# A change to a kernel

A Trainium2 kernel in raw Bass. Each change is traced through the code before it is run; then its result is given, and at the end why.

## The inputs

From the reference program:

~~~python
kernel_name = 'mk_macaron_d2_jaxref_r8_249a4c'
~~~

The reference program's inputs, by name, type and shape:

~~~text
L0_attn_x: float32 [2, 1024, 128]
L0_attn_W_qkv: float32 [384, 128]
L0_attn_W_out: float32 [128, 128]
L0_attn_b_out: float32 [128]
L0_ffn_Wqkv: float32 [6, 128, 3072]
L0_ffn_q_scale: float32 [6, 64]
L0_ffn_k_scale: float32 [6, 64]
L0_ffn_Wo: float32 [6, 1024, 128]
L0_ffn_ln_g: float32 [6, 128]
L0_ffn_ln_b: float32 [6, 128]
L0_ffn_W1: float32 [6, 128, 682]
L0_ffn_b1: float32 [6, 682]
L0_ffn_W2: float32 [6, 341, 128]
L0_ffn_b2: float32 [6, 128]
L1_attn_w_q: float32 [128, 128]
L1_attn_w_k: float32 [128, 128]
L1_attn_w_v: float32 [128, 128]
L1_attn_w_o: float32 [128, 128]
L1_attn_b_o: float32 [128]
L1_attn_ln_g: float32 [128]
L1_attn_ln_b: float32 [128]
L1_ffn_w_router: float32 [8, 128]
L1_ffn_w_fc: float32 [8, 64, 128]
L1_ffn_w_proj: float32 [8, 128, 64]
~~~

## The kernel

This version passes the check below. Parts that the changes do not touch are left out, as marked.

~~~python
from contextlib import ExitStack
import concourse.bass as bass
from concourse import mybir
ALU = mybir.AluOpType
ACT = mybir.ActivationFunctionType
AX = mybir.AxisListType
F32 = mybir.dt.float32
F32R = mybir.dt.float32r
BF16 = mybir.dt.bfloat16
I32 = mybir.dt.int32
P = 128
D = 128
HALF = D // 2
BATCH = 2
SEQ = 1024
TPB = SEQ // P
TILES = BATCH * TPB
DEPTH = 6
HEADS = 16
DH = 64
RH = DH // 2
WIN = 32
# ... lines 23 to 28 left out
SLOTS = 20
NEG = -1e35
LN_EPS = 1e-5
LIN_EPS = 1e-6
PAIRS = HEADS // 2
# ... lines 34 to 38 left out
DK = D // H2
GQ = 4
NKB = SEQ // P
def slot(t):
    return t + 1 + (t >> 3)
# ... lines 44 to 49 left out
class Counts:
# ... lines 51 to 64 left out
    def mixed(self, s):
        return self.macaron * (NT + 7) + s - FIRST_STEP + 1
def build(nc, x_in, W, const, maskc, out):
    with ExitStack() as ctx:
# ... lines 69 to 71 left out
        def sem(name):
            if name not in sems:
                sems[name] = ctx.enter_context(nc.semaphore(name))
            return sems[name]
        psum = ctx.enter_context(nc.psum_tensor("psum", [P, 8, 512], F32))
        bank = [psum[:, i, :] for i in range(8)]
        X = sb("X", [P, SLOTS, D])
        Y = sb("Y", [P, TILES, D])
        ident = sb("ident", [P, P])
# ... lines 81 to 97 left out
        sq = sb("sq", [P, 2, 2, HEADS, RH])
        turn1 = sb("turn1", [P, 2, 2, HEADS, RH])
        turn2 = sb("turn2", [P, 2, 2, HEADS, RH])
# ... lines 101 to 104 left out
        qT = sb("qT", [P, PAIRS, P])
        kT = sb("kT", [P, 2, PAIRS, P])
# ... lines 107 to 115 left out
        aT = sb("aT", [P, PAIRS, P])
# ... lines 117 to 123 left out
        def flat(buf):
            names = "abcde"[0:len(buf.shape) - 1]
            return buf if len(names) == 1 else buf.rearrange("p %s -> p (%s)" % (" ".join(names), " ".join(names)))
# ... lines 127 to 133 left out
        mva = sb("mva", [P, TILES + 2, 2])
        rstda = sb("rstda", [P, TILES])
        wT = sb("wT", [P, 16, P])
        wrT = sb("wrT", [P, NE])
        bias = sb("bias", [P, D])
        at_bias = w1[0][:, 0:3 * D].rearrange("p (a f) -> p a f", f=D)
        kvT = sb("kvT", [P, D])
        mixk = sb("mixk", [P, D + 1])
        ones = sb("ones", [P, 1])
        warm = sb("warm", [P, 2])
        zden = sb("zden", [P, 4, 2])
# ... lines 145 to 164 left out
        def bc(ap, n):
            return ap.unsqueeze(2).broadcast_to([ap.shape[0], ap.shape[1], n])
        def sync_program(sp):
            ld = sem("const_loaded")
            sp.dma_start(ident[:, :], const[:, 0:128]).then_inc(ld, 16)
            sp.dma_start(rope[:, :, :, :].rearrange("p a t d -> p (a t d)"),
                         const[:, 384:384 + 4 * TPB * DH]).then_inc(ld, 16)
            xv = x_in.rearrange("b (s p) f -> p (b s) f", p=P)
            sp.dma_start(X[:, 1:TPB + 1, :], xv[:, 0:TPB, :]).then_inc(ld, 16)
            sp.dma_start(X[:, TPB + 2:2 * TPB + 2, :], xv[:, TPB:, :]).then_inc(ld, 16)
# ... lines 175 to 183 left out
            sp.dma_start(bias[:, :], W["L0_attn_b_out"].partition_broadcast(P)).then_inc(ld, 16)
# ... lines 185 to 188 left out
            sp.dma_start(quarter, const[:, 384 + 4 * TPB * DH:384 + 4 * TPB * DH + P]).then_inc(ld, 16)
# ... lines 190 to 211 left out
            sp.dma_start(ov[:, 0:TPB, :], X[:, 1:TPB + 1, :]).then_inc(sem("stored"), 16)
            sp.dma_start(ov[:, TPB:, :], X[:, TPB + 2:2 * TPB + 2, :]).then_inc(sem("stored"), 16)
            sp.wait_ge(sem("stored"), 32)
        def shift_tile(sp, at, n):
            y, z = Y[:, n % TILES, HALF:D], zs[:, n % 2, :]
# ... lines 217 to 220 left out
            row = zero_row if n % TPB == 0 else Y[P - 1:P, n % TILES - 1, HALF:D]
# ... lines 222 to 233 left out
        zero_row = const[1:2, 384 + 4 * TPB * DH:384 + 4 * TPB * DH + HALF]
# ... lines 235 to 238 left out
        def load_attention_slice(sp, layer, j):
# ... lines 240 to 243 left out
            elif j == WSLICES:
# ... lines 245 to 260 left out
        def load_unit_weights(sp, layer):
# ... lines 262 to 266 left out
            sp.dma_start(lng[:, i:i + 1], W["ln_g"][of, :].unsqueeze(1)).then_inc(s, 16)
            sp.dma_start(lnb[:, i:i + 1], W["ln_b"][of, :].unsqueeze(1)).then_inc(s, 16)
            for h in range(2):
                for j, (c0, m) in enumerate(FC):
                    sp.dma_start(b1[0:m, i, 3 * h + j:3 * h + j + 1],
                                 W["b1"][of, h * DI + c0:h * DI + c0 + m].unsqueeze(1)).then_inc(s, 16)
        S_BANK, PT_BANK = (0, 1), (0, 1)
        QK_BANK, V_BANK, GATE_BANK, UP_BANK = (2, 3, 4, 2), (3, 4), (2, 3, 4), (2, 3, 4)
# ... lines 275 to 278 left out
        def starts_batch(n):
            return n % TPB == 0
# ... lines 281 to 286 left out
        def two_blocks(block, back):
            rows, cols = list(block.ap)
            return bass.AP(block.tensor, block.offset, [rows, [back, 2], cols])
        def macaron_pe(pe, c):
            at = Counts(c)
            part, mixed = at.part, at.mixed
# ... lines 293 to 297 left out
            def project_qk(n, q):
# ... lines 299 to 302 left out
                pe.matmul(bank[b][:, :], xT[:, n // TPB % 2, bass.ts(n % TPB, P)],
# ... lines 304 to 306 left out
            def project_v(n, i):
                b = V_BANK[i]
                refill(b, ("v_kept", part(n, "v_kept", i)))
                t0 = P * (n % TPB) + 64 * i
                wv = wqkv[n // TILES % 2][:, 2 * INNER:3 * INNER].rearrange("p (h e d) -> p h e d", e=2, d=DH)
                for e in range(2):
                    mm = pe.matmul(bank[b][DH * e:DH * e + DH, :], xT[:, n // TPB % 2, t0:t0 + 64], wv[:, :, e, :],
                                   start=True, stop=True, skip_group_check=True)
                mm.then_inc(sem("v_projected"), 1)
            def turn_qk(n, i):
# ... lines 317 to 320 left out
                for j in range(4):
                    p = 4 * (i % 2) + j
                    mm = pe.transpose(bank[b][:, P * j:P * j + P], qkr[:, w, P * p:P * p + P], ident[:, :])
                mm.then_inc(sem("qk_turned"), 1)
            def scores(n):
# ... lines 326 to 328 left out
                for e in range(0 if n else 2):
                    pe.matmul(bank[S_BANK[e]][:, :].rearrange("p (h k) -> p h k", h=PAIRS), identb[:, :],
                              mask[:, :].unsqueeze(1).broadcast_to([P, PAIRS, NWIN]),
                              start=True, stop=False, skip_group_check=True)
                for p in range(PAIRS):
                    for w in range(BLK):
                        for e in range(2):
                            r0 = DH * e
                            out = bank[S_BANK[e]][WIN * w:WIN * w + WIN, NWIN * p:NWIN * p + NWIN]
                            q = qT[r0:r0 + DH, p, WIN * w:WIN * w + WIN]
                            k = kT[r0:r0 + DH, n % 2, p, :]
                            if w % 2:
                                keys = k[:, WIN * (w - 1):WIN * (w + 1)]
                            elif w == 0 and starts_batch(n):
                                out, keys = out[:, 0:WIN], k[:, 0:WIN]
                            else:
                                back = -WIN if w else (1 - 2 * (n % 2)) * PAIRS * P + P - WIN
                                keys = two_blocks(k[:, WIN * w:WIN * w + WIN], back)
                            mm = pe.matmul(out, q, keys, start=False, stop=True, skip_group_check=True)
# ... lines 348 to 361 left out
            def turn_p(n, i):
# ... lines 363 to 365 left out
                for j in range(4):
                    p = 4 * i + j
                    mm = pe.matmul(bank[b][:, P * j:P * j + P], prob[:, P * p:P * p + P], ident[:, :], start=(j == 0),
                                   stop=True, is_transpose=True, skip_group_check=True)
                mm.then_inc(sem("p_turned"), 1)
            def project_out(n):
                refill(WO_BANK, ("attn_added", part(n, "attn_added")))
                pe.wait_ge(sem("aT_kept"), part(n, "aT_kept", 1))
                for p in range(PAIRS):
                    mm = pe.matmul(bank[WO_BANK][:, 0:D], aT[:, p, :], wo[n // TILES % 2][:, p, :], start=(p == 0),
# ... lines 376 to 407 left out
            def step(s):
# ... lines 409 to 444 left out
                if on(x) or on(z):
# ... lines 446 to 452 left out
                    if on(x):
                        if x >= TILES:
                            pe.wait_ge(sem("unit_added"), at.group((x - TILES) // 4, "unit_added"))
                        mm = pe.transpose(bank[b][:, 0:P], Y[:, x % TILES, :], ident[:, :])
                    if on(z):
                        pe.wait_ge(sem("unit_normed"), part(z, "unit_normed"))
                        mm = pe.transpose(bank[b][:, ZN_AT:ZN_AT + P], zn[:, :], ident[:, :])
                    mm.then_inc(sem("mixed"), 1)
# ... lines 461 to 464 left out
        def four(b):
            return bank[b][:, :].rearrange("p (a b) -> p a b", a=4)
        def macaron_act(act, c):
            at = Counts(c)
            part, mixed = at.part, at.mixed
            def square(n, q):
# ... lines 471 to 473 left out
                act.activation(sq[:, q // 2, q % 2, :, :], bank[QK_BANK[q]][:, :].rearrange("p (h d) -> p h d", d=RH),
                               ACT.Square).then_inc(sem("squared"), 1)
            def keep_qk(n, i):
# ... lines 477 to 480 left out
                dst = qT[:, h0:h0 + 4, :] if i < 2 else kT[:, n % 2, h0:h0 + 4, :]
                act.activation(dst, four(TURN_BANK[i]), ACT.Copy).then_inc(sem("qk_kept"), 1)
            def keep_v(n, i):
                act.wait_ge(sem("v_projected"), part(n, "v_projected", i))
                act.activation(V[n % 3][:, i, :, :], bank[V_BANK[i]][:, :].rearrange("p (h d) -> p h d", d=DH),
                               ACT.Copy).then_inc(sem("v_kept"), 1)
            def feed_forward(s):
                g = gate_group(s)
                if g is not None:
                    lay = (DEPTH * c + g // 4) % 2
                    for i, (c0, m) in enumerate(FC):
                        act.wait_ge(sem("unit_gate"), at.group(g, "unit_gate", i))
                        act.activation(gel[0:m, i, :], bank[GATE_BANK[i]][0:m, :], ACT.Gelu,
                                       bias=b1[0:m, lay, 3 + i:4 + i]).then_inc(sem("gelu"), 1)
                    if s < NT:
                        act.activation(warm[:, g % 2:g % 2 + 1], ones[:, :], ACT.Exp).then_inc(sem("exp_table"), 1)
                        act.wait_ge(sem("exp_table"), (NG - 2) * c + g + 1)
            def step(s):
# ... lines 499 to 511 left out
                if on(z):
                    act.wait_ge(sem("unit_offset"), part(z, "unit_offset"))
                    if on(z - 1):
                        act.wait_ge(sem("mixed"), mixed(s - 1))
                    act.activation(zn[:, 0:HALF], Y[:, z % TILES, 0:HALF], ACT.Identity, bias=off[:, :],
                                   scale=rn[:, 32:33])
                    act.activation(zn[:, HALF:D], zs[:, z % 2, :], ACT.Identity, bias=off[:, :],
                                   scale=rn[:, 32:33]).then_inc(sem("unit_normed"), 1)
                if on(o):
                    act.wait_ge(sem("attended"), part(o, "attended"))
                    for i in range(2):
                        act.activation(aT[:, 4 * i:4 * i + 4, :], four(OUT_BANK[i]), ACT.Copy).then_inc(
# ... lines 524 to 532 left out
                if on(t):
                    for i in range(2):
                        act.wait_ge(sem("p_turned"), part(t, "p_turned", i))
                        act.activation(pT[:, 4 * i:4 * i + 4, :], four(PT_BANK[i]), ACT.Copy).then_inc(
                            sem("pT_kept"), 1)
                if on(t) and on(t + 1):
                    act.wait_ge(sem("pT_kept"), part(t, "pT_kept", 1))
                    both = psum[:, S_BANK[0]:S_BANK[0] + 2, :].rearrange("p a b -> p (a b)")
                    act.activation(both.rearrange("p (h k) -> p h k", k=NWIN),
                                   maskf[:, int(starts_batch(t + 1)), :].unsqueeze(1).broadcast_to([P, HEADS, NWIN]),
                                   ACT.Copy).then_inc(sem("masked"), 1)
                if on(x) or on(z):
                    act.wait_ge(sem("mixed"), mixed(s))
                if on(x):
                    c0 = P * (x % TPB)
                    act.activation(xT[0:HALF, x // TPB % 2, c0:c0 + P], bank[MIX_BANK][0:HALF, 0:P], ACT.Copy)
                    act.activation(xT[HALF:D, x // TPB % 2, c0 + 1:c0 + P + 1], bank[MIX_BANK][HALF:D, 0:P],
                                   ACT.Copy).then_inc(sem("xT_kept"), 1)
                if on(z):
# ... lines 552 to 555 left out
                    act.activation(xnT[:, z // 4 % 2, P * (z % 4):P * (z % 4) + P], bank[MIX_BANK][:, ZN_AT:ZN_AT + P],
                                   ACT.Identity, bias=lnb[:, lay:lay + 1], scale=lng[:, lay:lay + 1]).then_inc(
# ... lines 558 to 562 left out
        def macaron_dve(dve, c):
            at = Counts(c)
            part, mixed = at.part, at.mixed
            def rotate(n, q):
# ... lines 567 to 572 left out
                src = bank[QK_BANK[q]][:, :].rearrange("p (h d) -> p h d", d=RH)
                for tr in range(2):
                    dst = (turn1[:, w, a, :, :], turn2[:, w, 1 - a, :, :])[tr]
                    i = a ^ tr
                    tab = ropes[n % 2][:, 2 * w + tr, RH * i:RH * i + RH]
                    e = dve.tensor_tensor(dst, src, tab.unsqueeze(1).broadcast_to([P, HEADS, RH]), ALU.mult)
                e.then_inc(sem("turned"), 1)
            def rsqrt(s):
                n0 = NEWTON * (at.step(s) - 1)
                dve.tensor_tensor(rt[:, :], rn[:, :], rn[:, :], ALU.mult).then_inc(sem("newton"), 1)
                dve.wait_ge(sem("newton"), n0 + 1)
                dve.scalar_tensor_tensor(rt[:, :], rt[:, :], -0.5, ss[:, :], ALU.mult, ALU.mult).then_inc(
                    sem("newton"), 1)
                dve.wait_ge(sem("newton"), n0 + 2)
                dve.scalar_tensor_tensor(rn[:, :], rt[:, :], 1.5, rn[:, :], ALU.add, ALU.mult).then_inc(
                    sem("newton"), 1)
                dve.wait_ge(sem("newton"), n0 + 3)
                dve.tensor_tensor(rt[:, :], rn[:, :], rn[:, :], ALU.mult).then_inc(sem("newton"), 1)
                dve.wait_ge(sem("newton"), n0 + 4)
                dve.tensor_tensor(rt[:, :], rt[:, :], ss[:, :], ALU.mult).then_inc(sem("newton"), 1)
                dve.wait_ge(sem("newton"), n0 + 5)
                dve.scalar_tensor_tensor(rt[:, :], rt[:, :], -10.0 / 3.0, rt[:, :], ALU.add, ALU.mult).then_inc(
                    sem("newton"), 1)
                dve.wait_ge(sem("newton"), n0 + 6)
                dve.scalar_tensor_tensor(rn[:, :], rt[:, :], 5.0, rn[:, :], ALU.add, ALU.mult).then_inc(
                    sem("rnorm"), 1)
            def lengths(n, w):
                dve.wait_ge(sem("squared"), part(n, "squared", 2 * w + 1))
                dve.tensor_reduce(ss[:, 16 * w:16 * w + 16], sq[:, w, :, :, :].rearrange("p a h d -> p h a d"),
                                  AX.XY, ALU.add).then_inc(sem("summed"), 1)
            def feed_forward(s):
                g = up_group(s)
                if g is not None:
                    lay = (DEPTH * c + g // 4) % 2
                    for i, (c0, m) in enumerate(FC):
                        dve.wait_ge(sem("unit_up"), at.group(g, "unit_up", i))
                        dve.wait_ge(sem("gelu"), at.group(g, "gelu", i))
                        dve.scalar_tensor_tensor(gT[0:m, i, :], bank[UP_BANK[i]][0:m, :], b1[0:m, lay, i:i + 1],
                                                 gel[0:m, i, :], ALU.add, ALU.mult).then_inc(sem("gated"), 1)
                g = out_group(s)
                if g is not None:
                    dve.wait_ge(sem("unit_out"), at.group(g, "unit_out"))
                    y4 = Y[:, 4 * (g % 4):4 * (g % 4) + 4, :]
                    dve.tensor_tensor(y4, four(UNIT_BANK), y4, ALU.add).then_inc(sem("unit_added"), 1)
                    if g >= NG - 4:
                        dve.wait_ge(sem("unit_added"), at.group(g, "unit_added"))
                        t0 = 4 * (g % 4)
                        xs = X[:, slot(t0):slot(t0) + 4, :]
                        dve.scalar_tensor_tensor(xs, y4, 0.5, xs, ALU.mult, ALU.add).then_inc(sem("x_updated"), 1)
                        dve.wait_ge(sem("x_updated"), 4 * c + g % 4 + 1)
                        tile_stats(dve, range(t0, t0 + 4))
            def step(s):
# ... lines 625 to 627 left out
                if on(t):
                    dve.wait_ge(sem("scores"), part(t, "scores"))
                    both = psum[:, S_BANK[0]:S_BANK[0] + 2, :].rearrange("p a b -> p (a b)")
                    dve.tensor_reduce(nmax[:, :], both.rearrange("p (h k) -> p h k", k=NWIN), AX.X, ALU.max,
# ... lines 632 to 635 left out
                    dve.tensor_tensor(prob[:, :].rearrange("p (h e k) -> p e h k", e=2, k=NWIN),
                                      both.rearrange("p (e h k) -> p e h k", e=2, k=NWIN),
                                      nmax[:, :].rearrange("p (e h) -> p e h", e=2).unsqueeze(3).broadcast_to(
                                          [P, 2, PAIRS, NWIN]), ALU.add).then_inc(sem("centred"), 1)
# ... lines 640 to 650 left out
                if on(t):
                    dve.wait_ge(sem("exp_done"), part(t, "exp_done"))
                    dve.tensor_reduce(den[:, :], prob[:, :].rearrange("p (h k) -> p h k", k=NWIN), AX.X,
                                      ALU.add).then_inc(sem("totals"), 1)
# ... lines 655 to 662 left out
                if on(v):
                    dve.wait_ge(sem("unit_moments"), part(v, "unit_moments"))
                    dve.tensor_scalar(ss[:, 32:33], mv[:, 1:2], LN_EPS, 64.0 / 9.0, ALU.add, ALU.mult).then_inc(
# ... lines 666 to 678 left out
                dve.tensor_scalar(rn[:, :].bitcast(I32), ss[:, :].bitcast(I32), -0.5, MAGIC, ALU.mult,
                                  ALU.add).then_inc(sem("guessed"), 1)
                dve.wait_ge(sem("guessed"), at.step(s))
                rsqrt(s)
                if on(o):
                    dve.wait_ge(sem("attn_out"), part(o, "attn_out"))
                    dve.tensor_tensor(Y[:, o % TILES, :], bank[WO_BANK][:, 0:D], Y[:, o % TILES, :],
                                      ALU.add).then_inc(sem("attn_added"), 1)
# ... lines 687 to 690 left out
        def macaron_pool(pool, c):
            at = Counts(c)
            part, mixed = at.part, at.mixed
            def scale(n, w):
# ... lines 695 to 698 left out
                pool.tensor_tensor(qkr[:, w, :].rearrange("p (h a d) -> p a h d", a=2, d=RH), turn1[:, w, :, :, :],
                                   r.unsqueeze(1).unsqueeze(3).broadcast_to([P, 2, HEADS, RH]),
                                   ALU.mult).then_inc(sem("qk_rotated"), 1)
            def scale_ropes(n):
# ... lines 703 to 707 left out
                pool.tensor_tensor(ropes[n % 2][:, :, :], rope[:, :, n % TPB, :], qks[:, layer % 2, :, :],
                                   ALU.mult).then_inc(sem("ropes_scaled"), 1)
            def add(n, w):
                pool.wait_ge(sem("turned"), part(n, "turned", 2 * w + 1))
                t1 = turn1[:, w, :, :, :].rearrange("p a h d -> p (a h d)")
                pool.tensor_tensor(t1, t1, turn2[:, w, :, :, :].rearrange("p a h d -> p (a h d)"), ALU.add).then_inc(
                    sem("added"), 1)
            def step(s):
# ... lines 716 to 720 left out
                if on(t):
                    pool.wait_ge(sem("inverted"), part(t, "inverted"))
                    pv = prob[:, :].rearrange("p (h k) -> p h k", k=NWIN)
                    pool.tensor_tensor(pv, pv, bc(rden[:, :], NWIN), ALU.mult).then_inc(sem("normalised"), 1)
                if on(u):
                    add(u, 0)
                    add(u, 1)
                if on(v):
# ... lines 729 to 731 left out
                    pool.tensor_scalar(off[:, :], mv[:, 0:1], rn[:, 32:33], -1.0, ALU.mult, ALU.mult).then_inc(
# ... lines 733 to 737 left out
        def tile_stats(dve, tiles):
            for t in tiles:
                dve.bn_stats(stt[:, t, :], X[:, slot(t), :]).then_inc(sem("x_stats"), 1)
        def stats_dve(dve, n, tiles):
            tile_stats(dve, tiles)
            dve.wait_ge(sem("x_stats"), TILES * n)
            for t in range(TILES):
                dve.bn_aggr(mva[:, t, :], stt[:, t, :]).then_inc(sem("x_moments"), 1)
        def stats_pool(pool, n):
            pool.wait_ge(sem("x_moments"), TILES * n)
            pool.tensor_tensor(rstda[:, :], mva[:, 0:TILES, 1], eps[:, :], ALU.add).then_inc(sem("x_var"), 1)
            pool.wait_ge(sem("x_var"), n)
            pool.tensor_tensor(rstda[:, :], rstda[:, :], half[:, 0:TILES], ALU.pow).then_inc(sem("x_rstd"), 1)
        def norm_dve(dve, n):
            dve.wait_ge(sem("x_rstd"), n)
            for t in range(TILES):
                dve.tensor_scalar(Y[:, t, :], X[:, slot(t), :], mva[:, t, 0:1], rstda[:, t:t + 1], ALU.subtract,
                                  ALU.mult)
        def norm_tiles_dve(dve, out8, batch, done):
            for i in range(TPB):
                t = TPB * batch + i
                dve.tensor_scalar(out8[:, i, :], X[:, bass.ds((TPB + 1) * batch + 1 + i, 1), :].rearrange(
                    "p a f -> p (a f)"),
                    mva[:, bass.ds(t, 1), 0:1].rearrange("p a b -> p (a b)"), rstda[:, bass.ds(t, 1)],
                    ALU.subtract, ALU.mult).then_inc(sem(done), 1)
        stage8 = aT
        yT8 = qT
        def turn8_pe(pe, name, n8, n):
            for h in range(2):
                pe.wait_ge(sem(name + "_normed"), n8)
                for i in range(4):
                    mm = pe.transpose(bank[h][:, P * i:P * i + P], stage8[:, 4 * h + i, :], ident[:, :])
                mm.then_inc(sem(name + "_turned%d" % h), 1)
        def turn8_act(act, name, n):
            for h in range(2):
                act.wait_ge(sem(name + "_turned%d" % h), n)
                act.activation(yT8[:, 4 * h:4 * h + 4, :], bank[h][:, :].rearrange("p (a b) -> p a b", a=4),
# ... lines 775 to 853 stand in the diff
        ex_h2 = [flat(buf[:, :, :, :, :]).rearrange("p (m t) -> p m t", m=4) for buf in (turn1, sq)]
        ex_g2 = [flat(turn2[:, :, :, :, :]).rearrange("p (m t) -> p m t", m=4),
                 flat(qkr[:, :, :]).rearrange("p (m t) -> p m t", m=4)]
        EG = TILES // 4
        def experts_pe(pe, c):
            def route(j):
                n = EG * c + j + 1
                pe.wait_ge(sem("ex_normed"), 4 * n)
                for i in range(4):
                    mm = pe.transpose(bank[0][:, P * i:P * i + P], ex_y[n % 2][:, i, :], ident[:, :])
                mm.then_inc(sem("ex_turned"), 1)
                pe.wait_ge(sem("ex_yT"), n)
                for i in range(4):
                    mm = pe.matmul(bank[1][:, NE * i:NE * i + NE], ex_yT[n % 2][:, i, :], wrT[:, :], start=True,
                                   stop=True)
                mm.then_inc(sem("ex_logits"), 1)
            def widen(j, m):
                n = EG * c + j + 1
                k = 4 * (n - 1) + m
                if k >= 2:
                    pe.wait_ge(sem("ex_leaky"), k - 1)
                pe.matmul(bank[3 + m % 2][:, :], wT[:, 8 + m, :], ex_yT[n % 2].rearrange("p a b -> p (a b)"),
                          start=True, stop=True).then_inc(sem("ex_fc"), 1)
            def choose(j):
                n = EG * c + j + 1
                pe.wait_ge(sem("ex_onehot"), n)
                for i in range(4):
                    mm = pe.transpose(bank[2][0:NE, P * i:P * i + P], onehot[:, i, :], ident[:, :])
# ... lines 882 to 890 left out
            def narrow(j):
# ... lines 892 to 894 left out
                for m in range(4):
                    pe.wait_ge(sem("ex_gated"), 4 * (n - 1) + m + 1)
                    for i in range(4):
                        mm = pe.matmul(bank[7][:, P * i:P * i + P], ex_g2[n % 2][:, m, P * i:P * i + P],
                                       wT[:, 12 + m, :], start=(m == 0 and i == 0), stop=(m == 3),
# ... lines 900 to 916 left out
        def experts_act(act, c):
            def keep(j):
                n = EG * c + j + 1
                act.wait_ge(sem("ex_turned"), n)
                act.activation(ex_yT[n % 2], bank[0][:, :].rearrange("p (a b) -> p a b", a=4), ACT.Copy).then_inc(
                    sem("ex_yT"), 1)
            def halve(j, m):
# ... lines 924 to 928 left out
                act.activation(ex_l[:, m, :], bank[3 + m % 2][:, :], ACT.Copy, scale=0.5).then_inc(
# ... lines 930 to 940 left out
            keep(0)
            square(0)
            for j in range(EG):
                n = EG * c + j + 1
                if j + 1 < EG:
                    keep(j + 1)
# ... lines 947 to 949 left out
                act.activation(onehotT[:, :, :], bank[2][0:NE, :].rearrange("p (a b) -> p a b", a=4),
                               ACT.Copy).then_inc(sem("ex_onehotT"), 1)
                if j + 1 < EG:
                    square(j + 1)
        def experts_dve(dve, c):
            def norm(j):
                n = EG * c + j + 1
                if n > 2:
                    dve.wait_ge(sem("ex_turned"), n - 2)
                for i in range(4):
                    t = 4 * j + i
                    dve.tensor_scalar(ex_y[n % 2][:, i, :], X[:, slot(t), :], mva[:, t, 0:1], rstda[:, t:t + 1],
                                      ALU.subtract, ALU.mult).then_inc(sem("ex_normed"), 1)
            def rank(j):
# ... lines 964 to 969 left out
                dve.tensor_reduce(lmax[:, :], logits, AX.X, ALU.max).then_inc(sem("ex_lmax"), 1)
# ... lines 971 to 974 left out
                dve.tensor_tensor(cand[:, :, :], cand[:, :, :],
                                  erank[:, :].unsqueeze(1).broadcast_to([P, 4, NE]), ALU.mult).then_inc(
                    sem("ex_ranked"), 1)
                dve.wait_ge(sem("ex_ranked"), n)
                dve.tensor_reduce(lmax[:, :], cand[:, :, :], AX.X, ALU.max).then_inc(sem("ex_first"), 1)
# ... lines 980 to 988 left out
            def gate(j, m):
# ... lines 990 to 995 left out
                dve.tensor_tensor(ex_g2[n % 2][:, m, :], bank[5 + m % 2][:, :], ex_h2[n % 2][:, m, :],
                                  ALU.mult).then_inc(sem("ex_gated"), 1)
            norm(0)
            norm(1)
# ... lines 1000 to 1002 left out
            for j in range(EG):
# ... lines 1004 to 1013 left out
                if j + 2 < EG:
                    norm(j + 2)
                dve.wait_ge(sem("ex_out"), n)
                xs = X[:, slot(4 * j):slot(4 * j) + 4, :]
                dve.scalar_tensor_tensor(xs, bank[7][:, :].rearrange("p (a b) -> p a b", a=4), 0.5, xs,
                                         ALU.mult, ALU.add).then_inc(sem("ex_added"), 1)
        GROUPS, SECTIONS = BATCH * H2 // GQ, 2 * BATCH * H2 // GQ
# ... lines 1021 to 1023 left out
        at_yT = flat(kT[:, :, :, :])
        at_v = flat(scratch[:, :, :])[:, 0:BATCH * NKB * H2 * (DK + 1)].rearrange(
            "p (k h c) -> p k h c", h=H2, c=DK + 1)
        at_pT = [buf[:, j, :] for buf in (flat(b[:, :, :, :, :]).rearrange("p (j q) -> p j q", j=4)
                                          for b in (turn1, turn2, sq)) for j in range(4)]
        at_raw = qkr
        at_low = [flat(V[2][:, :, :, :]), flat(aT[:, :, :])]
        at_max = flat(gel[:, :, :])[:, 0:2 * 512].rearrange("p (s q) -> p s q", s=2)
        at_oT = [gT[:, 0, :], gT[:, 1, :]]
        at_o = wqkv[1][:, 0:TILES * D].rearrange("p (t f) -> p t f", f=D)
        at_all = flat(rope[:, :, :, :])
        at_res = flat(turn1[:, :, :, :, :]).rearrange("p (t f) -> p t f", f=D)
        at_w = flat(qT[:, :, :])
        hi = [flat(V[i][:, :, :, :]).bitcast(F32R) for i in range(2)]
# ... lines 1038 to 1072 left out
        def attention2_pe(pe):
# ... lines 1074 to 1078 left out
            for i in range(4):
                pe.wait_ge(sem("at_normed"), 4 * i + 4)
                for j in range(4):
                    mm = pe.transpose(bank[i][:, P * j:P * j + P], Y[:, 4 * i + j, :], ident[:, :])
                mm.then_inc(sem("at_turned"), 1)
            for i in range(4):
# ... lines 1085 to 1087 left out
                for j in range(4):
                    t = 4 * i + j
                    mm = pe.matmul(bank[RING[i % 3]][:, P * j:P * j + P], at_yT[:, P * t:P * t + P], wT[:, 6, :],
# ... lines 1091 to 1111 left out
            def turn_max(i):
# ... lines 1113 to 1115 left out
                for j in range(4):
                    mm = pe.transpose(bank[r][:, P * j:P * j + P], at_max[:, i % 2, P * j:P * j + P], ident[:, :])
# ... lines 1118 to 1140 left out
            def turn_out(i):
# ... lines 1142 to 1144 left out
                for j in range(4):
                    mm = pe.transpose(bank[r][:, P * j:P * j + P], at_oT[i % 2][:, P * j:P * j + P], ident[:, :])
# ... lines 1147 to 1164 left out
            for i in range(4):
                for j in range(4):
                    mm = pe.transpose(bank[i][:, P * j:P * j + P], at_o[:, 4 * i + j, :], ident[:, :])
                mm.then_inc(sem("at_all_turned"), 1)
            for i in range(4):
                pe.wait_ge(sem("at_all_kept"), i + 1)
                for j in range(4):
                    t = 4 * i + j
                    mm = pe.matmul(bank[4 + i][:, P * j:P * j + P], at_all[:, P * t:P * t + P], wT[:, 7, :],
                                   start=True, stop=True)
                mm.then_inc(sem("at_out"), 1)
        def attention2_act(act):
            for i in range(4):
                act.wait_ge(sem("at_turned"), i + 1)
                act.activation(at_yT[:, 512 * i:512 * i + 512], bank[i][:, :], ACT.Copy).then_inc(sem("at_yT"), 1)
            def keep_raw(n, w, h):
# ... lines 1181 to 1183 left out
                act.activation(at_raw[:, w, 512 * h:512 * h + 512], bank[RING_OF["proj", (n, w, h)]][:, :], ACT.Copy,
                               scale=(float(DK) ** -0.5, 1.0)[w]).then_inc(sem("at_raw"), 1)
            for j in SLOTS2:
# ... lines 1187 to 1189 left out
                if i is not None:
                    act.wait_ge(sem("at_m_turned"), i + 1)
                    act.activation(mrow[i % 2][:, :], bank[RING_OF["max", i]][:, :], ACT.Copy).then_inc(
                        sem("at_m"), 1)
                i = keep_section(j)
                if i is not None:
# ... lines 1196 to 1198 left out
                    act.activation(at_oT[i % 2], bank[O_BANK][:, :], ACT.Copy).then_inc(sem("at_o_kept"), 1)
# ... lines 1200 to 1205 left out
            for i in range(4):
                act.wait_ge(sem("at_all_turned"), i + 1)
                act.activation(at_all[:, 512 * i:512 * i + 512], bank[i][:, :], ACT.Copy).then_inc(
                    sem("at_all_kept"), 1)
        def attention2_dve(dve):
            for t in range(TILES):
                dve.tensor_scalar(Y[:, t, :], X[:, slot(t), :], mva[:, t, 0:1], rstda[:, t:t + 1],
                                  ALU.subtract, ALU.mult).then_inc(sem("at_normed"), 1)
# ... lines 1214 to 1216 left out
            for w in range(2):
                src = wT[:, 4 + w, :].rearrange("p (h d) -> p h d", d=DK)
                dst = at_w[:, 512 * w:512 * w + 512].rearrange("p (h c d) -> p h c d", c=4, d=DK)
                for copy in range(4):
                    dve.tensor_copy(dst[:, :, copy, :], src).then_inc(sem("at_weights"), 1)
# ... lines 1222 to 1232 left out
            def stack(n, w):
# ... lines 1234 to 1237 left out
                dve.tensor_tensor((qst, kst)[w][n % 2][:, :], at_raw[:, w, :], at_low[w], ALU.add).then_inc(
# ... lines 1239 to 1243 left out
            for j in SLOTS2:
# ... lines 1245 to 1248 left out
                if u is not None:
# ... lines 1250 to 1253 left out
                    dve.tensor_reduce(at_max[:, i % 2, c:c + 1], psum[:, b:b + 2, :].rearrange("p a b -> p (a b)"),
                                      AX.X, ALU.max, negate=True).then_inc(sem("at_maxed"), 1)
                i = out_section(j)
                if i is not None:
# ... lines 1258 to 1264 left out
                    t0 = TPB * b + 4 * qh
                    dve.tensor_tensor(at_o[:, t0:t0 + 4, 32 * g:32 * g + 32].rearrange("p t (r d) -> p t r d", d=DK),
                                      o[:, :, :, 0:DK], orec[:, :, :].unsqueeze(3).broadcast_to([P, 4, GQ, DK]),
                                      ALU.mult).then_inc(sem("at_o"), 1)
            res = at_res
            dve.wait_ge(sem("at_weighed"), 8 * SECTIONS)
            for i in range(4):
                dve.wait_ge(sem("at_out"), i + 1)
                dve.tensor_tensor(res[:, 4 * i:4 * i + 4, :], bank[4 + i][:, :].rearrange("p (a b) -> p a b", a=4),
                                  Y[:, 4 * i:4 * i + 4, :], ALU.add).then_inc(sem("at_res"), 1)
            dve.wait_ge(sem("at_res"), 4)
            dve.wait_ge(sem("late_loaded"), 48)
            dve.tensor_tensor(res, res, at_bias[:, 0, :].unsqueeze(1).broadcast_to([P, TILES, D]),
                              ALU.add).then_inc(sem("at_biased"), 1)
# ... lines 1279 to 1284 left out
            for t in range(TILES):
                e = dve.bn_aggr(mva[:, t, :], stt[:, t, :])
            e.then_inc(sem("at_moments"), 1)
            dve.wait_ge(sem("at_rstd"), 1)
            for t in range(TILES):
                dve.tensor_scalar(res[:, t, :], res[:, t, :], mva[:, t, 0:1], rstda[:, t:t + 1],
                                  ALU.subtract, ALU.mult).then_inc(sem("at_renormed"), 1)
            dve.wait_ge(sem("at_renormed"), TILES)
            dve.tensor_tensor(res, res, at_bias[:, 1, :].unsqueeze(1).broadcast_to([P, TILES, D]),
                              ALU.mult).then_inc(sem("at_scaled"), 1)
            dve.wait_ge(sem("at_scaled"), 1)
            dve.tensor_tensor(res, res, at_bias[:, 2, :].unsqueeze(1).broadcast_to([P, TILES, D]),
                              ALU.add).then_inc(sem("at_shifted"), 1)
            dve.wait_ge(sem("at_shifted"), 1)
            for b in range(BATCH):
                xs = X[:, (TPB + 1) * b + 1:(TPB + 1) * (b + 1), :]
                dve.tensor_tensor(xs, xs, res[:, TPB * b:TPB * b + TPB, :], ALU.add)
        def attention2_pool(pool):
            def split(n, w):
                pool.wait_ge(sem("at_high"), 2 * n + w + 1)
                pool.tensor_scalar(at_low[w], hi[w].bitcast(F32), stackc[:, 2 * w + 1:2 * w + 2], 0.0, ALU.mult,
                                   ALU.add).then_inc(sem("at_parts"), 1)
                pool.tensor_scalar(at_raw[:, w, :], at_raw[:, w, :], stackc[:, 2 * w:2 * w + 1], 0.0, ALU.mult,
                                   ALU.add).then_inc(sem("at_parts"), 1)
# ... lines 1309 to 1312 left out
            pool.tensor_tensor(rstda[:, :], mva[:, 0:TILES, 1], eps[:, :], ALU.add).then_inc(sem("at_var"), 1)
            pool.wait_ge(sem("at_var"), 1)
            pool.tensor_tensor(rstda[:, :], rstda[:, :], half[:, 0:TILES], ALU.pow).then_inc(sem("at_rstd"), 1)
# ... lines 1316 to 1320 left out
        def _(pe):
            pe.wait_ge(sem("const_loaded"), LOADS)
            for i in range(16):
                mm = pe.transpose(bank[i // 4][:, P * (i % 4):P * (i % 4) + P], raw_w[:, i, :], ident[:, :])
                mm.then_inc(sem("weights_turned"), 1)
            pe.transpose(bank[4][:, 0:NE], raw_r[0:NE, :], ident[0:NE, 0:NE]).then_inc(sem("weights_turned"), 1)
            finish_phase(pe, 1)
            for i, (kind, c) in enumerate(STAGES):
                finish_phase(pe, i + 2)
                if kind == "macaron":
                    macaron_pe(pe, c)
                elif kind == "linear":
                    linear_pe(pe)
                elif kind == "experts":
# ... lines 1335 to 1339 left out
        def _(act):
            for i in range(4):
                act.wait_ge(sem("weights_turned"), 4 * i + 4)
                act.activation(wT[:, 4 * i:4 * i + 4, :], bank[i][:, :].rearrange("p (a b) -> p a b", a=4), ACT.Copy)
            act.wait_ge(sem("weights_turned"), 17)
            act.activation(wrT[:, :], bank[4][:, 0:NE], ACT.Copy)
            finish_phase(act, 1)
            for i, (kind, c) in enumerate(STAGES):
                finish_phase(act, i + 2)
                if kind == "macaron":
                    macaron_act(act, c)
                elif kind == "linear":
                    linear_act(act)
                elif kind == "experts":
# ... lines 1354 to 1358 left out
        def _(dve):
# ... lines 1360 to 1364 left out
            dve.memset(ones[:, :], 1.0)
            dve.wait_ge(sem("const_loaded"), LOADS)
            dve.tensor_copy(identb[:, :], ident[:, :])
            dve.tensor_copy(selb[:, :, :], sel[:, :, :])
            dve.tensor_copy(onesr[:, :], quarter)
            dve.tensor_copy(maskf[:, :, :].rearrange("p a b -> p (a b)"), masks)
            dve.tensor_copy(mask[:, :], masks[:, NWIN:2 * NWIN])
            finish_phase_dve(dve, 1)
            for i, (kind, c) in enumerate(STAGES):
                in_macaron = i > 0 and STAGES[i - 1][0] == "macaron"
                if i and not in_macaron:
                    dve.drain().then_inc(sem("stage_done"), 1)
                    dve.wait_ge(sem("stage_done"), sum(k != "macaron" for k, _ in STAGES[0:i]))
                stats_dve(dve, i + 1, () if in_macaron else range(TILES))
                if kind == "macaron":
                    norm_dve(dve, i + 1)
                finish_phase_dve(dve, i + 2)
                if kind == "macaron":
                    macaron_dve(dve, c)
                elif kind == "linear":
                    linear_dve(dve)
                elif kind == "experts":
                    experts_dve(dve, c)
                else:
                    attention2_dve(dve)
            finish_phase_dve(dve, END)
        @block.gpsimd
        def _(pool):
            finish_phase(pool, 1)
            for i, (kind, c) in enumerate(STAGES):
                stats_pool(pool, i + 1)
# ... lines 1396 to 1401 stand in the diff
_INS = ['L0_attn_x', 'L0_attn_W_qkv', 'L0_attn_W_out', 'L0_attn_b_out', 'L0_ffn_Wqkv', 'L0_ffn_q_scale',
        'L0_ffn_k_scale', 'L0_ffn_Wo', 'L0_ffn_ln_g', 'L0_ffn_ln_b', 'L0_ffn_W1', 'L0_ffn_b1', 'L0_ffn_W2',
        'L0_ffn_b2', 'L1_attn_w_q', 'L1_attn_w_k', 'L1_attn_w_v', 'L1_attn_w_o', 'L1_attn_b_o',
        'L1_attn_ln_g', 'L1_attn_ln_b', 'L1_ffn_w_router', 'L1_ffn_w_fc', 'L1_ffn_w_proj']
def shape_constants():
    import numpy as np
    f = np.float32
    tri = np.zeros((P, 384 + 4 * TPB * DH + P), f)
    tri[::32, 384 + 4 * TPB * DH:] = 1.0
    tri[:, 0:128] = np.eye(P)
    tri[:, 128:256] = np.eye(P, k=1)
    tri[P - 1, 256] = 1.0
    pair = np.arange(0, DH, 2, dtype=f)
    inv_freq = (f(1.0) / (f(10000.0) ** (pair / f(DH)))).astype(f)
    t = np.arange(SEQ, dtype=f)
    freqs = (t[:, None] * inv_freq[None, :]).astype(f)
    base = ((pair + f(0.4 * DH)) / f(1.4 * DH)).astype(f)
    power = (t - f(SEQ // 2)) / f(WIN // 2)
    scale = (base[None, :] ** power[:, None]).astype(f)
    cos, sin = np.cos(freqs).astype(f), np.sin(freqs).astype(f)
    inv = (f(1.0) / scale).astype(f)
    third = f(0.375)
    tabs = [np.concatenate([a, b], -1) for a, b in (
        (f(3.0) * cos * scale, f(3.0) * cos * scale), (-f(3.0) * sin * scale, f(3.0) * sin * scale),
        (third * cos * inv, third * cos * inv), (-third * sin * inv, third * sin * inv))]
    tri[:, 384:384 + 4 * TPB * DH] = np.stack([a.reshape(TPB, P, DH).transpose(1, 0, 2) for a in tabs], 1).reshape(P, -1)
    window, i = np.arange(P)[:, None] // WIN, np.arange(P)[:, None] % WIN
# ... lines 1429 to 1442 left out
def kernel(**inputs):
# ... lines 1444 to 1453 left out
    for name, a in named.items():
        arrays[f"in_{name}_dram"] = a
        args[name] = nc.dram_tensor(f"in_{name}_dram", a.shape, _mybir.dt.from_np(a.dtype), kind="ExternalInput").ap()
    o = nc.dram_tensor("out_0_dram", (BATCH, SEQ, D), _mybir.dt.float32, kind="ExternalOutput").ap()
# ... lines 1458 to 1462 left out
~~~

## The check

Each version is built for the chip and then run in the instruction-level simulator with its race detector on. The run must end, and the outputs must be finite and agree with the reference within bounds. A version can fail by a data race, a semaphore race, a deadlock, NaN or inf, wrong values, a read of memory that it has not written, or a refusal by the build. The simulator fills memory that was never written with NaN and refuses most reads of bytes that still belong to an earlier tile. The race detector takes semaphore waits and drains, with what follows from them, as order. Queue order serves between TensorE's matmuls and transposes, except in the row-tile case below; on another engine it does not order a compute instruction's write after an earlier compute instruction's read, whatever the distance. It also counts as data races, when nothing orders them, two engines on one PSUM bank and 32-partition quadrant, reads included; two matmuls from different row tiles of one tiling mode into one bank and quadrant; and two Pool instructions in which different Q7 cores both read or both write the same 16 partitions, the cores being counted from each operand's start partition. A wait on an engine's compute instruction covers its earlier compute instructions. Most reads of SBUF or PSUM bytes last written under another tensor's name are refused, padding included.

## Change 1, to the kernel above

~~~diff
--- before.py
+++ after.py
@@ -775,79 +775,149 @@
                                ACT.Copy).then_inc(sem(name + "_yT%d" % h), 1)
         def flat8(buf):
             return buf[:, :, :].rearrange("p a b -> p (a b)")
-        lin_q = flat(turn1[:, 0, :, :, :])
-        lin_k = flat(turn1[:, 1, :, :, :]).rearrange("p (t f) -> p t f", f=D)
-        lin_v = flat(sq[:, 0, :, :, :]).rearrange("p (t f) -> p t f", f=D)
+        lin_y = [aT, kT[:, 0, :, :]]
+        lin_yT = [qT, kT[:, 1, :, :]]
+        lin_q = [flat(buf[:, 0, :, :, :]) for buf in (turn1, turn2)]
+        lin_k = [flat(buf[:, 1, :, :, :]).rearrange("p (t f) -> p t f", f=D) for buf in (turn1, turn2)]
+        lin_v = [flat(sq[:, i, :, :, :]).rearrange("p (t f) -> p t f", f=D) for i in range(2)]
         def linear_pe(pe):
-            with pe.Fori(0, BATCH) as b:
-                n = b + 1
-                turn8_pe(pe, "lin", TPB * n, n)
-                pe.wait_ge(sem("lin_yT0"), n)
-                pe.wait_ge(sem("lin_yT1"), n)
+            def turn(b):
                 for h in range(2):
-                    pe.matmul(bank[2 + h][:, :], wT[:, 0, :], flat8(yT8)[:, 512 * h:512 * h + 512], start=True,
-                              stop=True).then_inc(sem("lin_q%d" % h), 1)
+                    pe.wait_ge(sem("lin_normed"), TPB * b + 4 * h + 4)
+                    for i in range(4):
+                        mm = pe.transpose(bank[h][:, P * i:P * i + P], lin_y[b][:, 4 * h + i, :], ident[:, :])
+                    mm.then_inc(sem("lin_turned"), 1)
+            def queries(b):
+                for h in range(2):
+                    pe.wait_ge(sem("lin_yT"), 2 * b + h + 1)
+                    pe.matmul(bank[2 * (1 - b) + h][:, :], wT[:, 0, :],
+                              lin_yT[b].rearrange("p a b -> p (a b)")[:, 512 * h:512 * h + 512], start=True,
+                              stop=True).then_inc(sem("lin_q"), 1)
+            def keys_values(b):
                 for i in range(TPB):
-                    mm = pe.matmul(bank[4 + i // 2][:, 256 * (i % 2):256 * (i % 2) + 256], yT8[:, i, :],
+                    if b and i % 2 == 0:
+                        pe.wait_ge(sem("lin_added"), i + 2)
+                    mm = pe.matmul(bank[4 + i // 2][:, 256 * (i % 2):256 * (i % 2) + 256], lin_yT[b][:, i, :],
                                    wT[:, 1:3, :].rearrange("p a b -> p (a b)"), start=True, stop=True)
                     if i % 2:
                         mm.then_inc(sem("lin_kv"), 1)
-                pe.wait_ge(sem("lin_kv_kept"), n)
+            def state(b):
+                pe.wait_ge(sem("lin_q_kept"), 2)
+                if b:
+                    pe.wait_ge(sem("lin_mix_kept"), 2)
                 for i in range(TPB):
-                    mm = pe.matmul(bank[0][:, 0:D], lin_v[:, i, :], lin_k[:, i, :], start=(i == 0),
+                    pe.wait_ge(sem("lin_k_kept"), 4 * b + i // 2 + 1)
+                    pe.wait_ge(sem("lin_v_kept"), 4 * b + i // 2 + 1)
+                    mm = pe.matmul(bank[2][:, 0:D], lin_v[b][:, i, :], lin_k[b][:, i, :], start=(i == 0),
                                    stop=(i == TPB - 1))
                 mm.then_inc(sem("lin_state"), 1)
                 for i in range(TPB):
-                    mm = pe.matmul(bank[1][:, 0:1], lin_k[:, i, :], ones[:, :], start=(i == 0),
+                    mm = pe.matmul(bank[3][:, 0:1], lin_k[b][:, i, :], ones[:, :], start=(i == 0),
                                    stop=(i == TPB - 1))
                 mm.then_inc(sem("lin_ksum"), 1)
-                pe.wait_ge(sem("lin_state_kept"), n)
-                pe.matmul(bank[2][:, 0:D], kvT[:, :], wT[:, 3, :], start=True, stop=True).then_inc(
+            def mix(b):
+                pe.wait_ge(sem("lin_state_kept"), b + 1)
+                pe.matmul(bank[3][:, 256:256 + D], kvT[:, :], wT[:, 3, :], start=True, stop=True).then_inc(
                     sem("lin_mixed"), 1)
-                pe.wait_ge(sem("lin_mix_kept"), n)
+            def apply(b):
+                pe.wait_ge(sem("lin_mix_kept"), 2 * b + 2)
+                pe.wait_ge(sem("lin_q_kept"), 2 * b + 2)
                 for i in range(TPB):
                     mm = pe.matmul(bank[4 + i // 2][:, 256 * (i % 2):256 * (i % 2) + D + 1],
-                                   lin_q[:, P * i:P * i + P], mixk[:, :], start=True, stop=True)
+                                   lin_q[b][:, P * i:P * i + P], mixk[:, :], start=True, stop=True)
                     if i % 2:
                         mm.then_inc(sem("lin_out"), 1)
+            turn(0)
+            queries(0)
+            keys_values(0)
+            turn(1)
+            state(0)
+            mix(0)
+            queries(1)
+            apply(0)
+            keys_values(1)
+            state(1)
+            mix(1)
+            apply(1)
         def linear_act(act):
-            with act.Fori(0, BATCH) as b:
-                turn8_act(act, "lin", b + 1)
+            def keep(b):
+                for h in range(2):
+                    act.wait_ge(sem("lin_turned"), 2 * b + h + 1)
+                    act.activation(lin_yT[b][:, 4 * h:4 * h + 4, :], four(h), ACT.Copy).then_inc(sem("lin_yT"), 1)
+            def values(b):
+                for i in range(4):
+                    act.wait_ge(sem("lin_kv"), 4 * b + i + 1)
+                    src = bank[4 + i][:, :].rearrange("p (t a f) -> p t a f", t=2, a=2)
+                    act.activation(lin_v[b][:, 2 * i:2 * i + 2, :], src[:, :, 1, :], ACT.Copy).then_inc(
+                        sem("lin_v_kept"), 1)
+            def state(b):
+                act.wait_ge(sem("lin_state"), b + 1)
+                if b:
+                    act.wait_ge(sem("lin_mixed"), b)
+                act.activation(kvT[:, :], bank[2][:, 0:D], ACT.Copy).then_inc(sem("lin_state_kept"), 1)
+            keep(0)
+            values(0)
+            keep(1)
+            state(0)
+            values(1)
+            state(1)
+        def linear_pool(pool):
+            for b in range(BATCH):
+                pool.wait_ge(sem("lin_normed"), TPB * (b + 1))
+                xs = X[:, (TPB + 1) * b + 1:(TPB + 1) * (b + 1), :]
+                pool.tensor_tensor(xs, xs, bias[:, :].unsqueeze(1).broadcast_to([P, TPB, D]), ALU.add).then_inc(
+                    sem("lin_biased"), 1)
         def linear_dve(dve):
-            with dve.Fori(0, BATCH) as b:
-                n = b + 1
-                norm_tiles_dve(dve, stage8, b, "lin_normed")
+            def norm(b):
+                for i in range(TPB):
+                    t = TPB * b + i
+                    dve.tensor_scalar(lin_y[b][:, i, :], X[:, slot(t), :], mva[:, t, 0:1], rstda[:, t:t + 1],
+                                      ALU.subtract, ALU.mult).then_inc(sem("lin_normed"), 1)
+            def queries(b):
                 for h in range(2):
-                    dve.wait_ge(sem("lin_q%d" % h), n)
-                    dve.tensor_scalar(lin_q[:, 512 * h:512 * h + 512], bank[2 + h][:, :], 0.0, LIN_EPS,
+                    dve.wait_ge(sem("lin_q"), 2 * b + h + 1)
+                    dve.tensor_scalar(lin_q[b][:, 512 * h:512 * h + 512], bank[2 * (1 - b) + h][:, :], 0.0, LIN_EPS,
                                       ALU.max, ALU.add).then_inc(sem("lin_q_kept"), 1)
+            def keys(b):
                 for i in range(4):
-                    dve.wait_ge(sem("lin_kv"), 4 * (n - 1) + i + 1)
+                    dve.wait_ge(sem("lin_kv"), 4 * b + i + 1)
                     src = bank[4 + i][:, :].rearrange("p (t a f) -> p t a f", t=2, a=2)
-                    dve.tensor_scalar(lin_k[:, 2 * i:2 * i + 2, :], src[:, :, 0, :], 0.0, LIN_EPS, ALU.max, ALU.add)
-                    e = dve.tensor_copy(lin_v[:, 2 * i:2 * i + 2, :], src[:, :, 1, :])
-                e.then_inc(sem("lin_kv_kept"), 1)
-                dve.wait_ge(sem("lin_state"), n)
-                dve.tensor_copy(kvT[:, :], bank[0][:, 0:D]).then_inc(sem("lin_state_kept"), 1)
-                dve.wait_ge(sem("lin_ksum"), n)
-                dve.tensor_copy(mixk[:, D:D + 1], bank[1][:, 0:1])
-                dve.wait_ge(sem("lin_mixed"), n)
-                dve.tensor_copy(mixk[:, 0:D], bank[2][:, 0:D]).then_inc(sem("lin_mix_kept"), 1)
+                    dve.tensor_scalar(lin_k[b][:, 2 * i:2 * i + 2, :], src[:, :, 0, :], 0.0, LIN_EPS, ALU.max,
+                                      ALU.add).then_inc(sem("lin_k_kept"), 1)
+            def mixed(b):
+                dve.wait_ge(sem("lin_ksum"), b + 1)
+                if b:
+                    dve.wait_ge(sem("lin_out"), 4 * b)
+                dve.tensor_copy(mixk[:, D:D + 1], bank[3][:, 0:1]).then_inc(sem("lin_mix_kept"), 1)
+                dve.wait_ge(sem("lin_mixed"), b + 1)
+                dve.tensor_copy(mixk[:, 0:D], bank[3][:, 256:256 + D]).then_inc(sem("lin_mix_kept"), 1)
+            def add(b):
+                dve.wait_ge(sem("lin_biased"), b + 1)
+                if b:
+                    dve.wait_ge(sem("lin_added"), TPB * b)
                 for i in range(4):
-                    dve.wait_ge(sem("lin_out"), 4 * (n - 1) + i + 1)
+                    k = 4 * b + i + 1
+                    dve.wait_ge(sem("lin_out"), k)
                     src = bank[4 + i][:, :].rearrange("p (t f) -> p t f", t=2)
                     dve.tensor_scalar(zden[:, i, :], src[:, :, D], LIN_EPS, None, ALU.add).then_inc(
                         sem("lin_den"), 1)
-                    dve.wait_ge(sem("lin_den"), 4 * b + i + 1)
+                    dve.wait_ge(sem("lin_den"), k)
                     dve.reciprocal(zden[:, i, :], zden[:, i, :]).then_inc(sem("lin_inv"), 1)
-                    dve.wait_ge(sem("lin_inv"), 4 * b + i + 1)
+                    dve.wait_ge(sem("lin_inv"), k)
                     for j in range(2):
-                        xs = X[:, bass.ds((TPB + 1) * b + 1 + 2 * i + j, 1), :].rearrange("p a f -> p (a f)")
-                        e = dve.scalar_tensor_tensor(xs, src[:, j, 0:D], zden[:, i, j:j + 1], xs, ALU.mult,
-                                                     ALU.add).then_inc(sem("lin_added"), 1)
-                dve.wait_ge(sem("lin_added"), TPB * n)
-                xs = X[:, bass.ds((TPB + 1) * b + 1, TPB), :]
-                dve.tensor_tensor(xs, xs, bias[:, :].unsqueeze(1).broadcast_to([P, TPB, D]), ALU.add)
+                        xs = X[:, slot(TPB * b + 2 * i + j), :]
+                        dve.scalar_tensor_tensor(xs, src[:, j, 0:D], zden[:, i, j:j + 1], xs, ALU.mult,
+                                                 ALU.add).then_inc(sem("lin_added"), 1)
+            norm(0)
+            norm(1)
+            queries(0)
+            keys(0)
+            mixed(0)
+            queries(1)
+            add(0)
+            keys(1)
+            mixed(1)
+            add(1)
         ex_y = [stage8[:, 4 * i:4 * i + 4, :] for i in range(2)]
         ex_yT = [yT8[:, 4 * i:4 * i + 4, :] for i in range(2)]
         ex_l = flat(kT[:, :, :, :]).rearrange("p (m t) -> p m t", m=4)
@@ -1396,6 +1466,8 @@
                 finish_phase(pool, i + 2)
                 if kind == "macaron":
                     macaron_pool(pool, c)
+                elif kind == "linear":
+                    linear_pool(pool)
                 elif kind == "attention":
                     attention2_pool(pool)
             finish_phase(pool, END)
~~~

### Trace

1. The diff, hunk by hunk.
- Aliases: `lin_y = [aT, kT[:, 0, :, :]]`, `lin_yT = [qT, kT[:, 1, :, :]]`; `lin_q`, `lin_k` over turn1/turn2 halves, `lin_v` over the two halves of sq.
- `linear_pe`: the Fori becomes `turn`, `queries`, `keys_values`, `state`, `mix`, `apply`, interleaved over two batches. Banks 0,1 (turn, queries(1)), 2,3 (queries(0), state, mix), 4 to 7 (keys/values, apply). Semaphores lin_normed, lin_turned, lin_yT, lin_q, lin_q_kept, lin_kv, lin_k_kept, lin_v_kept, lin_state, lin_ksum, lin_state_kept, lin_mixed, lin_mix_kept, lin_out, lin_added.
- `linear_act`: now keeps yT, the values and kvT.
- `linear_pool`: new; adds bias to X, raises lin_biased.
- `linear_dve`: norm, queries, keys, mixed, add.
- Dispatch: the Pool queue calls `linear_pool(pool)`.

2. Aliases. kT is `[P, 2, PAIRS, P]`, so `kT[:, 0]` is [P, 8, 128], like aT and qT. turn1, turn2 and sq are [P, 2, 2, 16, 32], so each half flattens to 1024 columns, or 8 tiles of 128. The operand sets of the two batches are disjoint. `lin_yT[0]` is qT itself and `.rearrange` is called on it; the printed code mostly slices first, and the definition of `sb` is left out, so that call is not judged.

3. Turn and queries. `norm(0)` raises lin_normed to 8, `norm(1)` to 16. turn(0) waits 4 and 8, turn(1) waits 12 and 16. ACT `keep(0)` waits lin_turned 1, 2; `keep(1)` waits 3, 4. Does turn(1) overwrite banks 0,1 while ACT reads them? queries(0) has already waited lin_yT 1 and 2 on the PE queue, so ACT has finished. queries(1) goes to banks 0,1 and waits lin_yT 3 then 4. Its h = 0 matmul writes bank 0 after yT 3, the read of bank 0; h = 1 follows yT 4. Closed.

4. keys_values(0) and its readers. PE writes `bank[4 + i // 2]`, with `if i % 2: mm.then_inc(sem("lin_kv"), 1)`, so lin_kv = 1 means bank 4 is complete and 4 means bank 7 is.
ACT, `values(0)`: `act.wait_ge(sem("lin_kv"), 4 * b + i + 1)`, then reads `src[:, :, 1, :]` of `bank[4 + i]`.
DVE, `keys(0)`: `dve.wait_ge(sem("lin_kv"), 4 * b + i + 1)`, then reads `src[:, :, 0, :]` of the same `bank[4 + i]`.
Question: is there any order between those two reads? For i = 0 both wait lin_kv 1. ACT reaches its read after keep(0). DVE reaches its read after norm(0), norm(1) and queries(0), waiting lin_q 1 and 2.
ACT's signal lin_v_kept is awaited only by PE in `state`; DVE's lin_k_kept likewise only by PE in `state`. Could lin_q carry an edge? It is raised by PE after lin_yT 1 and 2, which orders keep(0) before DVE's keys, but not values(0). Could lin_normed 16 carry one the other way? It precedes the keys. So for i = 0, 1, 2, 3 the ACT read and the DVE read of bank 4 + i are unordered.
They cover all 128 partitions, so every quadrant is shared. The Trainium skill's PSUM page says that two engines on one bank and quadrant at once collide, ScalarE read against VectorE read included, even on disjoint columns. The check counts reads too. Before the change DVE made both reads, in one queue. This is a race.

5. The same for batch 1. `values(1)` waits lin_kv 5 to 8, as does `keys(1)`; DVE comes from add(0), ACT from state(0). Again no semaphore runs between ACT's value read and DVE's key read of one bank.

6. state and mix on bank 3. state(0) waits lin_q_kept 2, so DVE's reads of banks 2,3 are over. The state goes to `bank[2][:, 0:D]`, the key sum to `bank[3][:, 0:1]` with lin_ksum.
ACT state(0) waits lin_state 1 and reads bank 2 while PE runs the key sum in bank 3: different banks, fine.
mix(0) waits only `lin_state_kept` 1, from ACT, then writes `bank[3][:, 256:256 + D]`. DVE `mixed(0)` waits lin_ksum 1 and reads `bank[3][:, 0:1]`. Does anything hold the mix until that read is done? lin_mix_kept 1 is raised by it, but PE first waits on lin_mix_kept in apply(0), after mix(0). ACT's wait does not pass through DVE. So a PE write and a DVE read of bank 3 are unordered: a second bank conflict, repeated in mix(1) against mixed(1). Columns differ, so the data is not at stake, but the bank and quadrants are the same. The old code had the key sum in bank 1 and the mix in bank 2.

7. apply(0) writes banks 4 to 7. The state loop waited lin_k_kept up to 4 and lin_v_kept up to 4, so both readers are done. mixk: lin_mix_kept 2. keys_values(1) waits lin_added 2, 4, 6, 8 at i = 0, 2, 4, 6; lin_added 2 covers both tiles of bank 4 and the denominators before them. state(1) waits lin_mix_kept 2, so DVE has read bank 3. ACT's read of bank 2 was covered by mix(0)'s wait. Closed.

8. Batch 1 reuse. kvT: ACT state(1) waits lin_mixed 1, so the mix has read it. mixk column D: mixed(1) waits lin_out 4, so apply(0) is complete. zden: add(1) waits lin_added 8. lin_den and lin_inv wait k = 4b + i + 1, one increment each. apply(1) waits lin_mix_kept 4 and lin_q_kept 4. Counts agree.

9. Pool. `pool.wait_ge(sem("lin_normed"), TPB * (b + 1))` gives 8 and 16, so DVE's reads of X for that batch are done before the in-place add. Slots 1 to 8 and 10 to 17 match `slot(t)`. DVE add(b) waits lin_biased b + 1. All operands are in SBUF, and each core works on its own partitions. Closed.

10. Deadlock check. PE: state(0) needs DVE keys(0) and ACT values(0); both depend only on earlier PE work. apply(0) needs mixed(0), which needs mix(0). queries(1) needs ACT keep(1), which precedes ACT state(0). keys_values(1) needs add(0), which follows DVE queries(1), supplied before apply(0). No cycle appears.

11. Weighing. Counts and values close. Two PSUM bank conflicts remain: ACT values against DVE keys on banks 4 to 7, met first, and PE mix against DVE's key-sum read on bank 3. Neither has an order on any schedule, so a detector that goes by semaphore order should report a data race, most likely the first of these.

Verdict before the run: it fails with a data race (chance of passing: 4 in 100).

### Result

The version failed with a data race.

~~~text
PsumBankConflict: PSUM bank conflict (core 0): Activation READ(psum) and the earlier DVE READ(psum) both use PSUM bank 4, partitions 0-31, and nothing orders them: the earlier instruction is DVE instruction #2981 and engine Activation is only synchronized with DVE instructions through #2970.
Prior Instruction I-62584 : DVE TensorScalarPtr wait:S[lin_kv]>=1 out=[dt.float32@turn1_set+1024:[[2048, 128], [1, 256]]] in=[dt.float32@psum_set+2048:[[4096, 128], [256, 2], [1, 128]], 0, 0.000001] op0=AluOpType.max reverse0=False op1=AluOpType.add reverse1=False apply_transpose=False is_tensor_scalar_addr=False is_scalar_tensor_tensor=False is_tensor_tensor_scan=False negate_second_output=False  update:S[lin_k_kept]++1
Current Instruction I-50465 : ACT Activation wait:S[lin_kv]>=1 out=[dt.float32@sq_set:[[2048, 128], [1, 256]]] in=[dt.float32@psum_set+2176:[[4096, 128], [256, 2], [1, 128]], 0, 1, 0] func=ActivationFunctionType.Copy  update:S[lin_v_kept]++1
~~~

## Trying a fix

Step 4 found this: DVE #2981 is the `keys(0)` read of bank 4, Activation's read is `values(0)`, and Activation is synchronized with DVE only through #2970. `values` needs a wait on `lin_k_kept`; step 6's bank 3 conflict needs one on `lin_mix_kept` in `mix`.

~~~diff
--- before.py
+++ after.py
@@ -818,4 +818,5 @@
             def mix(b):
                 pe.wait_ge(sem("lin_state_kept"), b + 1)
+                pe.wait_ge(sem("lin_mix_kept"), 2 * b + 1)
                 pe.matmul(bank[3][:, 256:256 + D], kvT[:, :], wT[:, 3, :], start=True, stop=True).then_inc(
                     sem("lin_mixed"), 1)
@@ -848,4 +849,5 @@
                 for i in range(4):
                     act.wait_ge(sem("lin_kv"), 4 * b + i + 1)
+                    act.wait_ge(sem("lin_k_kept"), 4 * b + i + 1)
                     src = bank[4 + i][:, :].rearrange("p (t a f) -> p t a f", t=2, a=2)
                     act.activation(lin_v[b][:, 2 * i:2 * i + 2, :], src[:, :, 1, :], ACT.Copy).then_inc(
~~~

Each value read now follows the key read of its bank, and each mix follows the key-sum read. The keys need no later ACT work, and `mixed(b)` raises `2 * b + 1` before it waits for `lin_mixed`, so neither wait closes a cycle. The second `lin_mix_kept` increment of a batch follows the mix, so the count is safe. A fault in the left-out lines or at a stage boundary remains possible. Chance of passing: 90 in 100.

The patched version passed the check.

The pass bears out the cause at bank 4 and shows the two waits together closing no cycle. The bank 3 hunk was not tested alone, and no run reported that conflict. The patched version was not run on a chip. It cures the fault and keeps the change's split of work; it gives up the overlap of ACT's value read with DVE's key read of the same bank. The kept `lin_kv` wait is already implied by `lin_k_kept`.

## Why change 1 failed

The deciding rule comes from the check: two engines' accesses to one PSUM bank and quadrant need an order, reads included. A shared wait on the producing matmul orders each reader after PE and what PE had already waited for, not after the other reader's read. In the passing kernel both reads ran on DVE, one in `tensor_scalar` and one in `tensor_copy`.

On a chip the results could be wrong as well. The Trainium skill's PSUM page gives such overlapping reads as PSUM_COLLISION, mostly with wrong data. Whether these two overlap depends on timing, since DVE first finishes `queries(0)`.

The trace in hindsight. The forecast before the first run was right, and step 4 decided it. One remark in step 6 does not hold for a chip: differing columns do not keep the data safe, since by the PSUM page colliding readers mostly get wrong data on disjoint columns too. The conflict that step 6 found stands in the code.

The failing run settles the bank 4 conflict. It stopped before it could show the one on bank 3, which the patched version removes with the `mix` wait for `lin_mix_kept` 2b + 1. ACT's wait for `lin_k_kept` 4b + i + 1 also removes batch 1's conflict of step 5. The pass agrees with steps 7 to 10 for the simulator, with two more waits in place. Step 2 left `sb` open; the build accepted the `.rearrange` on `lin_yT[0]`.

To carry over. When one of two accesses to a PSUM bank and quadrant moves to another engine, reads included, check for an order between the two, made by a semaphore directly or through other engines. A shared wait on the producing matmul gives two readers none, and disjoint columns do not remove the need.
